# A change to a kernel

A Trainium2 kernel in Tile. Each change is traced through the code before it is run; then its result is given, and at the end why.

## The inputs

From the reference program:

~~~python
kernel_name = 'mk_cond_seq_d4_seqx_r4_8acaa7'
~~~

The reference program's inputs, by name, type and shape:

~~~text
x: float32 [16, 256, 256]
itok_B_0_15: int32 [16]
itok_B_34_63: int32 [16]
fside_Bx16xSxS_0: float32 [16, 16, 256, 256]
itok_B_0_2: int32 [16]
condB_dt: float32 [16]
mask_Bx1xSxS_bk0: bool [16, 1, 256, 256]
L0_cond_down_W: float32 [64, 256]
L0_cond_down_b: float32 [64]
L0_cond_up_W: float32 [256, 64]
L0_cond_up_b: float32 [256]
L0_cond_expert_W: float32 [16, 64, 64]
L0_cond_expert_b: float32 [16, 64]
L0_cond_domain_emb: float32 [16, 64]
L0_cond_ln_gamma: float32 [256]
L0_cond_ln_beta: float32 [256]
L1_cond_W_ada: float32 [256, 512]
L1_cond_b_ada: float32 [512]
L1_cond_Wq: float32 [256, 256]
L1_cond_bq: float32 [256]
L1_cond_Wk: float32 [256, 256]
L1_cond_bk: float32 [256]
L1_cond_Wv: float32 [256, 256]
L1_cond_bv: float32 [256]
L1_cond_Wo: float32 [256, 256]
L1_cond_bo: float32 [256]
L1_cond_W1: float32 [256, 1024]
L1_cond_b1: float32 [1024]
L1_cond_W2: float32 [1024, 256]
L1_cond_b2: float32 [256]
L1_cond_g2: float32 [256]
L1_cond_beta2: float32 [256]
L2_cond_w1_nr: float32 [256, 256]
L2_cond_b1_nr: float32 [256]
L2_cond_w2_nr: float32 [256, 256]
L2_cond_b2_nr: float32 [256]
L2_cond_w1_tsr: float32 [256, 256]
L2_cond_b1_tsr: float32 [256]
L2_cond_w2_tsr: float32 [256, 256]
L2_cond_b2_tsr: float32 [256]
L2_cond_w1_sr: float32 [256, 512]
L2_cond_b1_sr: float32 [512]
L2_cond_w2_sr: float32 [512, 256]
L2_cond_b2_sr: float32 [256]
L2_cond_w3_sr: float32 [256, 256]
L2_cond_b3_sr: float32 [256]
L2_cond_gamma: float32 [256]
L2_cond_beta: float32 [256]
L3_cond_A_grid: float32 [2, 256, 256]
L3_cond_B_grid: float32 [3, 256, 256]
~~~

## The kernel

This version passes the check below. Parts that the changes do not touch are left out, as marked.

~~~python
import math
from contextlib import ExitStack
import numpy as np
import concourse.bass as bass
import concourse.tile as tile
from concourse import mybir
from concourse._compat import with_exitstack
from concourse.masks import make_identity
F32 = mybir.dt.float32
BF16 = mybir.dt.bfloat16
I32 = mybir.dt.int32
U8 = mybir.dt.uint8
AF = mybir.ActivationFunctionType
ALU = mybir.AluOpType
PSUM = bass.MemoryType.PSUM
P = 128
B, S, D = 16, 256, 256
NC = S // P
E, A = 16, 64
H, HD = 16, 16
F = 1024
NF = F // P
EPS = 1e-5
MASKED = -(2.0**100)
TWO_PI = 2.0 * math.pi
def _two_pi_parts():
    parts, rest = [], TWO_PI
    for bits in (11, 11):
        unit = 2.0 ** (math.floor(math.log2(rest)) - bits + 1)
        parts.append(math.floor(rest / unit) * unit)
        rest -= parts[-1]
    return [*parts, float(np.float32(rest))]
def _stencils():
    g = np.zeros((S, S), np.float32)
    h = np.zeros((S, S), np.float32)
    for i in range(1, S - 1):
        g[i, i - 1], g[i, i + 1] = -0.5, 0.5
        h[i, i - 1], h[i, i], h[i, i + 1] = 0.5, -1.0, 0.5
    g[0, :3] = (-1.5, 2.0, -0.5)
    g[S - 1, S - 3 :] = (0.5, -2.0, 1.5)
    h[0, :4] = (1.0, -2.5, 2.0, -0.5)
    h[S - 1, S - 4 :] = (-0.5, 2.0, -2.5, 1.0)
    return np.ascontiguousarray(g.T), np.ascontiguousarray(h.T)
def _columns():
    half = D // 2
    step = np.float32(-math.log(10000.0) / (half - 1))
    c = np.zeros((P, 4), np.float32)
    c[:, 0] = np.exp(np.arange(half, dtype=np.float32) * step)
    even = (np.arange(P) // HD) % 2 == 0
    c[:, 1] = np.where(even, 1.0 / math.sqrt(HD), 0.0)
    c[:, 2] = np.where(even, 0.0, 1.0 / math.sqrt(HD))
    c[:, 3] = np.arange(P)
    return c
COLUMN, COLUMNS = {}, 0
# ... lines 55 to 70 left out
    COLUMN[_name] = (COLUMNS, COLUMNS + _n)
    COLUMNS += _n
class Flow:
    LAG = {"PE": 0.28, "DVE": 0.1, "ACT": 0.1, "POOL": 0.15}
    def __init__(self, banks):
        self.clock = dict.fromkeys(self.LAG, 0.0)
        self.chains = []
        self.after = self.spent = 0.0
        self.free_at = [0.0] * banks
        self.table = None
    def add(self, gen, at, per):
        self.chains.append([gen, (self.after, 1), at, 1.0 / per, None])
    def take(self):
        at = min(self.free_at)
        n = self.free_at.index(at)
        self.after = max(self.after, at)
        self.free_at[n] = math.inf
        return n
    def bank(self, n=1):
        return sorted(self.free_at)[n - 1]
    def use(self, engine, cost, after=0.0):
        end = max(self.clock[engine], self.after, after) + cost
        self.clock[engine] = end
        return end + self.LAG[engine]
    def pe(self, cost, after=0.0):
        self.spent += cost
        return self.use("PE", cost, after)
    def dve(self, cost, after=0.0):
        return self.use("DVE", cost, after)
    def act(self, cost, after=0.0, table=None):
        if table and table != self.table:
            self.table = table
            cost += 1.3
        return self.use("ACT", cost, after)
    def pool(self, cost, after=0.0):
        return self.use("POOL", cost, after)
    def start(self, chain):
        at, n = chain[1]
        return max(at, self.clock["PE"], self.bank(n) if n else 0.0)
    def run(self):
        while self.chains:
            open_ = [c for c in self.chains if c[4] is None or c[4]()]
            assert open_, "no chain can go on"
            now = self.clock["PE"] + 0.05
            ready = [c for c in open_ if self.start(c) <= now]
            if ready:
                c = min(ready, key=lambda c: c[2])
            else:
                c = min(open_, key=lambda c: (self.start(c), c[2]))
            self.after, self.spent = max(c[1][0], self.clock["PE"] if not ready else 0.0), 0.0
            got = next(c[0], None)
            c[2] += self.spent * c[3]
            if got is None:
                self.chains.remove(c)
            elif callable(got):
                c[4] = got
            else:
                c[4] = None
                c[1] = got if isinstance(got, tuple) else (got, 1)
@with_exitstack
def chain_kernel(ctx: ExitStack, tc: tile.TileContext, t: dict, out: bass.AP):
    nc = tc.nc
    ctx.enter_context(tc.manual_schedule())
    BANKS = 7
    flow = Flow(BANKS)
    const = ctx.enter_context(tc.tile_pool(name="const", bufs=1))
    pp = ctx.enter_context(tc.tile_pool(name="ps", bufs=1, space=PSUM))
    def fixed(name, shape, dtype=F32, pool=const):
        return pool.tile(shape, dtype, name=name, tag=name)
    def load(name, src, shape, dtype=F32, engine=None, pool=const):
        got = fixed(name, shape, dtype, pool)
        (engine or nc.scalar).dma_start(out=got, in_=src)
        return got
    def rows(v):
        return v.partition_broadcast(P)
    def chunked(w):
        return w.rearrange("(k p) n -> p k n", p=P)
    numbers = {}
    def misc(name, shape):
        numbers[name] = n = flow.take()
        return pp.tile(shape, F32, name=name, tag=f"m{n}")
    def free(name, at):
        flow.free_at[numbers.pop(name)] = at
        return at
    xp = ctx.enter_context(tc.tile_pool(name="xp", bufs=2))
    side = ctx.enter_context(tc.tile_pool(name="side", bufs=4))
    tok = load("tok", rows(t["tokens"]), [P, 3 * B], I32, nc.sync)
    w_down = load("w_down", chunked(t["down_W"]), [P, NC, A])
    cols = load("cols", t["columns"], [P, COLUMNS])
    def columns(name):
        return cols[:, COLUMN[name][0] : COLUMN[name][1]]
# ... lines 162 to 165 left out
    def load_x(b):
        xs[b] = xp.tile([P, NC, 2 * D], F32, name=f"x{b}", tag="x")
        nc.sync.dma_start(out=xs[b], in_=chunked(t["x"][b]))
# ... lines 169 to 171 left out
    wp = ctx.enter_context(tc.tile_pool(name="wp", bufs=2))
    hp = ctx.enter_context(tc.tile_pool(name="hp", bufs=4))
    w_ada = wp.tile([P, NC, 2 * D], F32, name="w_ada", tag="d_w", bufs=1)
    nc.scalar.dma_start(out=w_ada, in_=chunked(t["W_ada"]))
    smalls = hp.tile([P, NC * S], F32, name="smalls", tag="d_ln", bufs=1)
    used = [0]
    def small(shape=(P, B)):
        n = math.prod(shape[1:])
        got = smalls[:, used[0] : used[0] + n]
        used[0] += n
        return got.rearrange("p (i b) -> p i b", b=B) if len(shape) == 3 else got
# ... lines 183 to 186 left out
    def steer(name, tok, n):
        f = fixed(f"{name}_f", [P, B])
        nc.vector.tensor_copy(f, tok)
        clip = fixed(f"{name}_clip", [P, B])
        nc.vector.tensor_scalar(clip, f, 0.0, float(n - 1), ALU.max, ALU.min)
        clip_i = fixed(f"{name}_clip_i", [P, B], I32)
        nc.vector.tensor_copy(clip_i, clip)
        valid = fixed(f"{name}_valid", [P, B])
        nc.vector.tensor_tensor(valid, clip, f, ALU.is_equal)
        return clip, clip_i, valid
# ... lines 197 to 204 left out
    def load_expert(b):
        e = nc.sync.value_load(e_idx[0:1, b : b + 1], min_val=0, max_val=E - 1)
        w = xp.tile([A, A], F32, name=f"e_w{b}", tag="e_w")
        nc.sync.dma_start(out=w, in_=t["expert_W"][bass.ds(e, 1)].rearrange("e a o -> a (e o)"))
        keep = xp.tile([A, A], F32, name=f"e_k{b}", tag="e_k")
        nc.gpsimd.tensor_scalar(keep, ident[:A, :A], e_keep[:, b : b + 1], None, ALU.mult)
        e_ws[b] = w, keep
    load_expert(0)
    HB = 4
    sides = {}
    def load_side(m):
        b, g = divmod(m, 4)
        sides[m] = side.tile([P, HB * NC, S], F32, name=f"side{b}_{g}", tag="side")
        first = (g // 2) * (H // 2) + g % 2
        for i in range(HB):
            nc.sync.dma_start(
                out=sides[m][:, i * NC : (i + 1) * NC, :],
                in_=t["side"][b, first + 2 * i].rearrange("(c p) k -> p c k", p=P),
            )
# ... lines 224 to 253 left out
    def timestep():
        cosine = angle(0.25, math.pi / 2)
        for i, red in enumerate((sine, cosine)):
            nc.scalar.activation(emb[:, i, :], red, AF.Sin)
        nc.scalar.activation(th, emb, AF.Tanh, scale=0.5)
        flow.dve(1.8)
        flow.act(3.5)
# ... lines 261 to 263 left out
    wq, wk, wv = (w_qkv[:, :, i * D : (i + 1) * D] for i in range(3))
# ... lines 265 to 267 left out
    def load_mask(b):
        m8s[b] = wp.tile([P, NC, S], U8, name=f"m8_{b}", tag="m8", bufs=1)
        nc.sync.dma_start(out=m8s[b], in_=t["mask"][b, 0].rearrange("(c p) k -> p c k", p=P))
    def spread_mask(b):
        negs[b] = wp.tile([P, NC, S], BF16, name=f"neg{b}", tag="neg", bufs=2)
        nc.gpsimd.tensor_scalar(negs[b], m8s.pop(b), MASKED, None, ALU.mult)
        flow.pool(1.6)
# ... lines 275 to 278 left out
    def later(name, src, shape):
        return load(name, src, shape, engine=nc.sync)
    load_side(1)
    wo = later("wo", chunked(t["Wo"]), [P, NC, D])
    load_side(2)
    load_side(3)
    w1 = later("w1", chunked(t["W1"]), [P, NC, F])
    rows_b = later("rows_b", rows(t["rows_b"]), [P, 3 * D + B])
    b2, ln3_g, ln3_b = (rows_b[:, i * D : (i + 1) * D] for i in range(3))
# ... lines 288 to 291 left out
    grids = later("grids", chunked(t["grids"]), [P, NC, 7 * S])
    a0_g, a1_g, b0_g, b1_g, w_g, g_m, h_m = (grids[:, :, i * S : (i + 1) * S] for i in range(7))
    def take_stats(name, src, after):
        mv = xp.tile([P, NC, 2], F32, name=f"mv{name}", tag="mv", bufs=8)
        for c in range(NC):
            st = xp.tile([P, 6], F32, name=f"st{name}_{c}", tag="st", bufs=4)
            nc.vector.bn_stats(st, src[:, c, :])
            nc.vector.bn_aggr(mv[:, c, :], st)
        at = flow.dve(1.0, after)
        rs = xp.tile([P, NC], F32, name=f"rs{name}", tag="rs", bufs=8)
        nc.gpsimd.tensor_scalar(rs, mv[:, :, 1], EPS, None, ALU.add)
        nc.gpsimd.tensor_tensor(rs, rs, inv_sqrt, ALU.pow)
        nb = xp.tile([P, NC], F32, name=f"nb{name}", tag="nb", bufs=8)
        nc.gpsimd.tensor_tensor(nb, mv[:, :, 0], rs, ALU.mult)
        nc.gpsimd.tensor_scalar(nb, nb, -1.0, None, ALU.mult)
        return (mv, rs, nb), flow.pool(1.5, at)
    def normalized(dst, src, stat):
        mv, rs, nb = stat
        if flow.clock["DVE"] <= flow.clock["ACT"]:
            for c in range(NC):
                nc.vector.tensor_scalar(
                    dst[:, c, :], src[:, c, :], mv[:, c, 0:1], rs[:, c : c + 1], ALU.subtract, ALU.mult
                )
            return flow.dve(0.9)
        for c in range(NC):
            nc.scalar.activation(
                dst[:, c, :], src[:, c, :], AF.Identity, bias=nb[:, c : c + 1], scale=rs[:, c : c + 1]
            )
        return flow.act(0.95)
    def normalized_affine(dst, src, stat, gamma, beta, tmp, hurry=False):
        if hurry:
            mv, rs, _ = stat
            for c in range(NC):
                nc.vector.scalar_tensor_tensor(
                    tmp[:, c, :], src[:, c, :], mv[:, c, 0:1], gamma, ALU.subtract, ALU.mult
                )
                nc.vector.scalar_tensor_tensor(
                    dst[:, c, :], tmp[:, c, :], rs[:, c : c + 1], beta, ALU.mult, ALU.add
                )
            return flow.dve(2.1)
        at = normalized(tmp, src, stat)
        both = [P, NC, D]
        nc.gpsimd.tensor_tensor(tmp, tmp, gamma.unsqueeze(1).to_broadcast(both), ALU.mult)
        nc.gpsimd.tensor_tensor(dst, tmp, beta.unsqueeze(1).to_broadcast(both), ALU.add)
        return flow.pool(2.7, at)
    def transposed(ps, src):
        for k in range(NC):
            for c in range(NC):
                nc.tensor.transpose(
                    ps[:, k, c * P : (c + 1) * P], src[:, c, k * P : (k + 1) * P], ident
                )
        return flow.pe(0.44)
    def taken_up(dst, ps, after):
        if flow.clock["DVE"] + 0.7 <= flow.clock["ACT"] + 0.58:
            nc.vector.tensor_copy(dst, ps)
            return flow.dve(0.7, after)
        nc.scalar.copy(dst, ps)
        return flow.act(0.58, after)
    vas = [fixed(f"c_va{i}", [P, NC, H // 2, 4, HD]) for i in range(2)]
    hids = [fixed(f"hid{i}", [A + 1, S]) for i in range(2)]
    for h in hids:
        nc.gpsimd.memset(h[A : A + 1, :], 1.0)
    e_add = fixed("e_add", [A, B])
    ada = fixed("ada", [P, 4, B])
    done = set()
    ready, ys, stats2 = {}, {}, {}
    def expert_bias():
        ps_b = misc("ps_b", [A, B])
        nc.tensor.matmul(ps_b, e_rows[:, :A], e_hot_valid[:E], start=True, stop=False)
        nc.tensor.matmul(ps_b, e_rows[:, A:], e_hot[:E], start=False, stop=True)
        nc.vector.tensor_copy(e_add, ps_b)
        return free("ps_b", flow.dve(0.2, flow.pe(0.5)))
# ... lines 364 to 377 left out
    def prepare():
        for b in range(B):
            w, keep = e_ws.pop(b)
            nc.gpsimd.tensor_scalar(w, w, e_valid[:A, b : b + 1], None, ALU.mult)
            nc.gpsimd.tensor_tensor(w, w, keep, ALU.add)
            flow.pool(0.6)
            xx = xs.pop(b)
            x, xt = xx[:, :, :D], xx[:, :, D:]
            ps_h = misc(f"a_h{b}", [A, S])
            for k in range(NC):
                nc.tensor.matmul(ps_h, w_down[:, k, :], xt[:, k, :], start=k == 0, stop=k == NC - 1)
            h1 = xp.tile([A, S], F32, name=f"a_h1{b}", tag="a_h1", bufs=1)
# ... lines 390 to 400 left out
            nc.tensor.matmul(ps_e, w, h1, start=True, stop=True)
            h2 = hids[b % 2]
            nc.vector.tensor_scalar(h2[:A], ps_e, e_add[:, b : b + 1], None, ALU.add)
            yield free(f"a_e{b}", flow.dve(0.48, flow.pe(0.45)))
            ps_u = misc(f"a_u{b}", [P, NC, D])
            for c in range(NC):
                nc.tensor.matmul(ps_u[:, c, :], h2[:, c * P : (c + 1) * P], up, start=True, stop=True)
# ... lines 408 to 413 left out
            tmp = xp.tile([P, NC, D], F32, name=f"b_tmp{b}", tag="b_tmp", bufs=1)
# ... lines 415 to 419 left out
                for va in vas:
                    nc.gpsimd.memset(va, 0.0)
            yield at, 0
            ln = xp.tile([P, NC, D], F32, name=f"c_ln{b}", tag="c_ln", bufs=1)
            yield normalized(ln, x, stat)
            if b > 2:
                yield lambda: ("finish", b - 3) in done
            ps_t = misc(f"c_t{b}", [P, NC, S])
            at = transposed(ps_t, ln)
            x_t = wp.tile([P, NC, S], F32, name=f"c_xt{b}", tag="c_xt", bufs=3)
            for k in range(NC):
                nc.scalar.activation(
                    x_t[:, k, :],
                    ps_t[:, k, :],
                    AF.Identity,
                    bias=ada[:, 2 + k, b : b + 1],
                    scale=ada[:, k, b : b + 1],
                )
            yield free(f"c_t{b}", flow.act(0.95, at))
            def project(w, name):
                ps = misc(f"{name}{b}", [P, NC, S])
                for m in range(NC):
                    for k in range(NC):
                        nc.tensor.matmul(
                            ps[:, m, :],
                            w[:, k, m * P : (m + 1) * P],
                            x_t[:, k, :],
                            start=k == 0,
                            stop=k == NC - 1,
                        )
                return ps, flow.pe(1.75)
            if b > 1:
                yield lambda: ("scores", 4 * (b - 2) + 3) in done
            ps_q, at = project(wq, "c_q")
            qz = wp.tile([P, 2, NC, S], F32, name=f"c_qz{b}", tag="c_qz")
            for m in range(NC):
                nc.vector.tensor_scalar(
# ... lines 457 to 463 left out
                    bias=bqz[:, m : m + 1],
                    scale=columns("odd"),
                )
            free(f"c_q{b}", flow.act(0.95, flow.dve(1.0, at)))
            yield 0.0
            ps_k, at = project(wk, "c_k")
            k_t = wp.tile([P, NC, S], F32, name=f"c_kt{b}", tag="c_kt")
            for m in range(NC):
                nc.scalar.activation(k_t[:, m, :], ps_k[:, m, :], AF.Identity, bias=bk[:, m : m + 1])
            free(f"c_k{b}", flow.act(0.95, at))
            yield 0.0
            if b > 1:
                yield lambda: ("gather", 4 * (b - 2) + 3) in done
# ... lines 477 to 494 left out
                )
            sums = wp.tile([P, NC, H], F32, name=f"c_sum{b}", tag="c_sum")
            ready[b] = x_t, qz, k_t, va, sums
            at = free(f"c_v{b}", flow.dve(0.75, at))
            done.add(("prepare", b))
            yield at
    QUADS = [(b, half, par) for b in range(B) for half in range(2) for par in range(2)]
    HH = H // 2
    weights, turned, c_ts, ctxs = {}, {}, {}, {}
    PR = 6
    def add_mask(m):
        both = [P, HB, NC * S]
        nc.gpsimd.dma_start(
            out=sides[m].rearrange("p (h c) k -> p h (c k)", h=HB),
            in_=negs[m // 4].rearrange("p c k -> p (c k)").unsqueeze(1).to_broadcast(both),
            accum_op=ALU.add,
        )
        return flow.pool(1.2) + 9.0
    def weigh():
        masked = {}
        at = 0.0
        for m, (b, half, par) in enumerate(QUADS):
# ... lines 517 to 538 left out
            for i in range(4):
# ... lines 540 to 542 left out
                sc = hp.tile([P, NC, S], F32, name=f"c_sc{m}_{i}", tag="c_sc", bufs=2)
                mx = hp.tile([P, NC], F32, name=f"c_mx{m}_{i}", tag="c_mx")
                pr = hp.tile([P, NC, S], F32, name=f"c_pr{m}_{i}", tag="c_pr", bufs=PR)
                for c in range(NC):
# ... lines 547 to 553 left out
                        op1=ALU.min,
                        accum_out=mx[:, c : c + 1],
                    )
                    at = flow.dve(0.37, max(at, masked[m]))
                    nc.scalar.activation(
                        pr[:, c, :],
                        sc[:, c, :],
                        AF.Exp,
                        bias=mx[:, c : c + 1],
                        scale=-1.0,
                        accum_out=sums[:, c, h : h + 1],
                    )
                    out_ = flow.act(0.5, at, "exp")
                free(f"c_s{m}_{i}", at)
                flow.spent += 1.06
                weights[4 * m + i] = pr, out_
# ... lines 570 to 572 left out
                        if to % 4 == 0:
                            spread_mask(to // 4)
                        masked[to] = add_mask(to)
                if i == 3 and m + 4 < len(QUADS):
                    if m % 4 == 0:
                        load_mask(b + 1)
                    load_side(m + 4)
                yield at, 0
    def attend():
        for m, (b, half, par) in enumerate(QUADS):
            for i in range(4):
                n = 4 * m + i
                yield lambda: ("weigh", n) in done
                pr, at = weights.pop(n)
                yield at
                ps_p = misc(f"c_pt{n}", [P, NC, S])
                at = transposed(ps_p, pr)
                p_t = hp.tile([P, NC, S], F32, name=f"c_pts{n}", tag="c_pts", bufs=4)
                at = free(f"c_pt{n}", taken_up(p_t, ps_p, at))
                turned[i] = p_t
                done.add(("turn", n))
            if par == 0 and m >= 2:
                yield lambda: ("divide", m // 2 - 1) in done
            yield at, 0
            if par == 0:
                ctxs[b, half] = pp.tile([P, S], F32, name=f"c_c{b}_{half}", tag="c_c", bufs=1)
            ps_c, va = ctxs[b, half], ready[b][3]
            for k in range(NC):
                for i in range(4):
                    nc.tensor.matmul(
                        ps_c[32 * i : 32 * i + 32, :],
                        va[:, k, 4 * half + i, 2 * par : 2 * par + 2, :].rearrange("p e d -> p (e d)"),
                        turned[i][:, k, :],
                        start=par == 0 and k == 0,
                        stop=par == 1 and k == NC - 1,
                    )
            at = flow.pe(1.06)
            done.add(("gather", m))
            if par == 1:
                flow.add(divide(b, half), -9.0, 1e9)
            yield 0.0, 0
    def divide(b, half):
        x_t, _, _, _, sums = ready[b]
        ps_c = ctxs.pop((b, half))
        rec = hp.tile([P, NC, HH], F32, name=f"c_rec{b}_{half}", tag="c_rec", bufs=2)
        nc.vector.reciprocal(rec, sums[:, :, half * HH : (half + 1) * HH])
        spread = hp.tile([P, NC, HH, HD], F32, name=f"c_spr{b}_{half}", tag="c_spr", bufs=1)
        nc.scalar.copy(spread, rec.unsqueeze(3).to_broadcast([P, NC, HH, HD]))
        yield flow.act(0.45, flow.dve(0.2))
        ps_r = misc(f"c_r{b}_{half}", [P, NC, P])
        for c in range(NC):
            nc.tensor.transpose(ps_r[:, c, :], spread[:, c].rearrange("p h d -> p (h d)"), ident)
        over = hp.tile([P, S], F32, name=f"c_over{b}_{half}", tag="c_over", bufs=1)
        nc.scalar.copy(over, ps_r.rearrange("p c q -> p (c q)"))
        at = free(f"c_r{b}_{half}", flow.act(0.38, flow.pe(0.22)))
        if half == 0:
            c_ts[b] = hp.tile([P, NC, S], F32, name=f"c_cts{b}", tag="c_cts", bufs=1)
        c_t = c_ts[b]
        nc.vector.tensor_tensor(c_t[:, half, :], ps_c, over, ALU.mult)
        done.add(("divide", 2 * b + half))
        yield flow.dve(0.42, at)
        if half == 0:
            return
        ps_o = misc(f"c_o{b}", [P, NC, D])
        for c in range(NC):
            tok_ = slice(c * P, (c + 1) * P)
            for k in range(NC):
# ... lines 640 to 647 left out
                )
        at = flow.pe(2.6)
        del ready[b], c_ts[b]
        y = xp.tile([P, NC, D], F32, name=f"y{b}", tag="y", bufs=3)
        for c in range(NC):
            nc.vector.tensor_tensor(y[:, c, :], ps_o[:, c, :], bo, ALU.add)
        at = free(f"c_o{b}", flow.dve(0.75, at))
        stat, at = take_stats(f"2_{b}", y, at)
        ys[b], stats2[b] = y, (stat, at)
        done.add(("finish", b))
        yield at
    def feed():
        for b in range(B):
            yield lambda: ("finish", b) in done
            stat, at = stats2.pop(b)
            yield at, 0
            y = ys[b]
            ln = hp.tile([P, NC, D], F32, name=f"d_ln{b}", tag="d_ln", bufs=1)
            yield normalized(ln, y, stat)
            ps_t = misc(f"d_t{b}", [P, NC, S])
            at = transposed(ps_t, ln)
            h_t = hp.tile([P, NC, S], F32, name=f"d_ht{b}", tag="d_ht", bufs=1)
            for k in range(NC):
                nc.scalar.activation(
                    h_t[:, k, :], ps_t[:, k, :], AF.Identity, bias=ln2_b[:, k : k + 1], scale=ln2_g[:, k : k + 1]
                )
            for c in range(NC):
                nc.gpsimd.tensor_tensor(y[:, c, :], y[:, c, :], b2, ALU.add)
                flow.pool(0.85)
            yield free(f"d_t{b}", flow.act(0.95, at))
            us = []
            for j in range(NF // 2):
                ps_f = misc(f"d_f{b}_{j}", [P, 2, S])
                th = hp.tile([P, 2, S], F32, name=f"d_th{b}_{j}", tag="d_th", bufs=1)
                z = hp.tile([P, 2, S], F32, name=f"d_z{b}_{j}", tag="d_z", bufs=4)
# ... lines 683 to 690 left out
                            stop=k == NC - 1,
                        )
                at = flow.pe(1.75)
                on_act = flow.clock["DVE"] > flow.clock["ACT"] + 0.5
                for i in range(2):
                    f = 2 * j + i
                    if on_act:
                        nc.scalar.activation(z[:, i, :], ps_f[:, i, :], AF.Identity, bias=b1[:, f : f + 1])
                    else:
                        nc.vector.tensor_scalar(z[:, i, :], ps_f[:, i, :], b1[:, f : f + 1], None, ALU.add)
                at = free(f"d_f{b}_{j}", (flow.act if on_act else flow.dve)(0.96, at))
                nc.scalar.activation(th, z, AF.Tanh, scale=0.851)
                at = flow.act(0.65, at)
                us.append(z)
                yield at, 0
                nc.vector.scalar_tensor_tensor(z, th, 1.0, z, ALU.add, ALU.mult)
                at = flow.dve(0.85, at)
                yield 0.0
            yield at
            for c in range(NC):
# ... lines 711 to 718 left out
                    )
                at = flow.pe(3.45)
                nc.vector.scalar_tensor_tensor(y[:, c, :], ps_o, 0.5, y[:, c, :], ALU.mult, ALU.add)
                at = free(f"d_o{b}_{c}", flow.dve(0.42, at))
                if c:
                    ys[b] = y, at
                    done.add(("feed", b))
# ... lines 726 to 748 left out
    branch = {}
    def load_branch(b):
        ci = nc.sync.value_load(chosen["idx"][0:1, b : b + 1], min_val=0, max_val=2)
        w = wp.tile([P, NC, 2 * D], F32, name=f"d_w{b}", tag="d_w", bufs=1)
        nc.sync.dma_start(
            out=w, in_=t["W_branch"][bass.ds(ci, 1)].rearrange("e (k p) n -> p (e k) n", p=P)
        )
        b_out = wp.tile([P, D], F32, name=f"d_bout{b}", tag="d_bout", bufs=1)
        nc.sync.dma_start(
            out=b_out, in_=t["bl_branch"][bass.ds(ci, 1)].rearrange("e n -> (e n)").partition_broadcast(P)
        )
        branch[b] = w[:, :, :D], w[:, :, D:], b_out
    rim = fixed("rim", [P, 2 * NC, 2, 4])
    INNER, BEFORE, BEHIND = slice(1, S - 1), slice(0, S - 2), slice(2, S)
    def at_ends(g, n):
        return [g[:, :, 0:n], g[:, :, S - n : S]]
    def combine_grids():
        ends_a, ends_b, ends_w, ends_a0 = (at_ends(g, 4) for g in (a1_g, b1_g, w_g, a0_g))
        v = nc.vector
        for e in range(2):
            for i in range(4):
                j = 3 - i if e else i
                to = rim[:, :NC, e, j : j + 1]
                a = (1.5, -2.0, 0.5, 0.0)[i] * (-1.0 if e else 1.0)
                v.tensor_scalar(to, ends_b[e][:, :, j : j + 1], (1.0, -2.5, 2.0, -0.5)[i], None, ALU.mult)
                if a:
                    v.scalar_tensor_tensor(to, ends_a[e][:, :, j : j + 1], a, to, ALU.mult, ALU.add)
                to = rim[:, NC:, e, j : j + 1]
                w = (-1.5, 2.0, -0.5, 0.0)[i] * (-1.0 if e else 1.0)
                v.tensor_scalar(to, ends_w[e][:, :, j : j + 1], w, None, ALU.mult)
                if i == 0:
                    v.tensor_tensor(to, to, ends_a0[e][:, :, j : j + 1], ALU.subtract)
        v.tensor_scalar(w_g, w_g, 0.5, None, ALU.mult)
        nc.gpsimd.tensor_scalar(a0_g, a0_g, -1.0, None, ALU.mult)
        for g in (a1_g, b1_g):
            nc.gpsimd.tensor_scalar(g, g, 0.5, None, ALU.mult)
        v.tensor_tensor(b1_g, b1_g, a1_g, ALU.subtract)
        v.scalar_tensor_tensor(a1_g, a1_g, 2.0, b1_g, ALU.mult, ALU.add)
        flow.dve(6.0)
        flow.pool(5.0)
        return b1_g, a1_g
    def either(dst, a, b, op, after, part=1.0):
        slow = max(flow.clock["POOL"], after) + 1.33 * part
        fast = max(flow.clock["DVE"], after) + 0.62 * part
        if slow <= fast + 2.0:
            nc.gpsimd.tensor_tensor(dst, a, b, op)
            return flow.pool(1.33 * part, after)
        nc.vector.tensor_tensor(dst, a, b, op)
        return flow.dve(0.62 * part, after)
    def end():
        def wide(name):
            return hp.tile([P, NC, S], F32, name=name, tag="g", bufs=8)
        for b in range(B):
            yield lambda: ("feed", b) in done
            if b == 0:
                p_g, m_g = combine_grids()
                load_branch(0)
                c_valid, b1_sel = chosen["valid"], chosen["b1"]
            y, at = ys.pop(b)
# ... lines 808 to 814 left out
            nc.gpsimd.tensor_scalar(b_out, b_out, c_valid[:, b : b + 1], None, ALU.mult)
            for c in range(NC):
                nc.gpsimd.tensor_tensor(y[:, c, :], y[:, c, :], b_out, ALU.add)
                flow.pool(1.25)
            yield at
            hid = [wide(f"d_hid{b}_{j}") for j in range(2)]
            ps_f = misc(f"d_g{b}", [P, 2, S])
            def hidden(j, w):
                for m in range(NC):
                    for k in range(NC):
                        nc.tensor.matmul(
                            ps_f[:, m, :],
                            w[:, k, m * P : (m + 1) * P],
                            x_t[:, k, :],
                            start=k == 0,
                            stop=k == NC - 1,
                        )
                for m in range(NC):
                    bias = b1_sr[:, m : m + 1] if j else b1_sel[:, b, m : m + 1]
                    nc.scalar.activation(hid[j][:, m, :], ps_f[:, m, :], AF.Gelu, bias=bias)
            hidden(0, w_in)
            at = flow.act(0.95, flow.pe(1.75), "gelu")
            with tc.If(named == 2):
                hidden(1, w1_sr)
                for m in range(NC):
# ... lines 840 to 860 left out
                    )
            at = flow.pe(1.75)
            nc.vector.scalar_tensor_tensor(y, ps_o, c_valid[:, b : b + 1], y, ALU.mult, ALU.add)
            at = free(f"d_y{b}", flow.dve(0.75, at))
            stat, at = take_stats(f"3_{b}", y, at)
            if b + 1 < B:
                load_branch(b + 1)
            yield at, 0
            tmp = wide(f"e_tmp{b}")
            f = y
            yield normalized_affine(f, y, stat, ln3_g, ln3_b, tmp, b == B - 1)
# ... lines 872 to 876 left out
            both_ends = xp.tile([P, 2 * NC, 2, 4], F32, name=f"e_rim{b}", tag="e_rim", bufs=1)
# ... lines 878 to 905 left out
            at_b = either(b0, f, b0_g, ALU.mult, 0.0)
            at_t = either(t_[:, :, INNER], t_[:, :, INNER], a0[:, :, INNER], ALU.add, max(at_t, at_a))
            nc.vector.scalar_tensor_tensor(y_, y_, dt[:, b : b + 1], f, ALU.mult, ALU.add)
            flow.dve(0.87, at_y)
            yield max(at_t, at_b)
            o = wide(f"e_o{b}")
            for c in range(NC):
# ... lines 913 to 919 left out
                nc.vector.scalar_tensor_tensor(
                    o[:, c, :], ps_d, dt[:, b : b + 1], y_[:, c, :], ALU.mult, ALU.add
                )
                at = free(f"e_d{b}_{c}", flow.dve(0.48, at))
                if c:
                    nc.scalar.activation(o, o, AF.Relu)
                    flow.act(0.65, at)
                    nc.sync.dma_start(out=out[b].rearrange("(c p) d -> p c d", p=P), in_=o)
                yield 0.0
    flow.add(prepare(), -1.35, 7.95)
    flow.add(weigh(), 0.0, 21.2)
    flow.add(attend(), 0.5, 11.3)
    flow.add(feed(), 1.6, 14.35)
    flow.add(end(), 2.65, 7.8)
    flow.run()
def _arrays(inputs):
    v = {k: np.asarray(a) for k, a in inputs.items()}
    l0, l1, l2, l3 = (
        {k[len(p) :]: a for k, a in v.items() if k.startswith(p)} for p in (f"L{i}_cond_" for i in range(4))
    )
    def cols(a):
        return a.reshape(-1, P).T
    c = np.zeros((P, COLUMNS), np.float32)
    def put(name, a):
        c[:, COLUMN[name][0] : COLUMN[name][1]] = a
    own = _columns()
    for i, n in enumerate(("freq", "even", "odd", "number")):
        put(n, own[:, i : i + 1])
    for n in ("b_ada", "bq", "bk", "b1", "g2", "beta2"):
        put(n, cols(l1[n]))
    put("b1_sr", cols(l2["b1_sr"][D:]))
    put("b2_sr", cols(l2["b2_sr"]))
    put("b1_branch", np.concatenate([cols(a) for a in (l2["b1_nr"], l2["b1_tsr"], l2["b1_sr"][:D])], 1))
    c[:A, COLUMN["down_b"][0]] = l0["down_b"]
    g, h = _stencils()
    a_grid, b_grid = l3["A_grid"], l3["B_grid"]
    arrays = {
        "tokens": np.concatenate([v["itok_B_0_15"], v["itok_B_34_63"], v["itok_B_0_2"]]),
        "x": np.concatenate([v["x"], v["x"].transpose(0, 2, 1)], 2),
        "side": v["fside_Bx16xSxS_0"],
        "mask": v["mask_Bx1xSxS_bk0"],
        "columns": c,
        "down_W": l0["down_W"].T,
        "up": np.concatenate([l0["up_W"].T, l0["up_b"][None]]),
        "expert_W": l0["expert_W"].transpose(0, 2, 1),
        "expert_rows": np.concatenate([l0["expert_b"], l0["domain_emb"]], 1),
        "rows_a": np.concatenate([l0["ln_gamma"], l0["ln_beta"], l1["bv"], l1["bo"]]),
        "rows_b": np.concatenate([l1["b2"], l2["gamma"], l2["beta"], v["condB_dt"]]),
        **{k: l1[k] for k in ("W_ada", "Wo", "W1", "W2")},
        "W_qkv": np.concatenate([l1["Wq"], l1["Wk"], l1["Wv"]], 1),
        "W_branch": np.stack(
            [
                np.concatenate(w, 1)
                for w in (
                    (l2["w1_nr"], l2["w2_nr"]),
                    (l2["w1_tsr"], l2["w2_tsr"]),
                    (l2["w1_sr"][:, :D], l2["w3_sr"]),
                )
            ]
        ),
        "bl_branch": np.stack([l2["b2_nr"], l2["b2_tsr"], l2["b3_sr"]]),
        "w_sr": np.concatenate([l2["w1_sr"][:, D:], l2["w2_sr"]]),
        "grids": np.concatenate([*a_grid, *b_grid, g, h], 1),
    }
    return {k: np.ascontiguousarray(a) for k, a in arrays.items()}
def kernel(**inputs):
# ... lines 986 to 989 left out
    t = {
        k: nc.dram_tensor(f"in_{k}", a.shape, mybir.dt.from_np(a.dtype), kind="ExternalInput").ap()
        for k, a in arrays.items()
    }
    out = nc.dram_tensor("out", (B, S, D), F32, kind="ExternalOutput").ap()
# ... lines 995 to 999 left out
~~~

## The check

Each version is built for the chip and then run in the instruction-level simulator with its race detector on. The run must end, and the outputs must be finite and agree with the reference within bounds. A version can fail by a data race, a semaphore race, a deadlock, NaN or inf, wrong values, a read of memory that it has not written, or a refusal by the build. The simulator fills memory that was never written with NaN and refuses most reads of bytes that still belong to an earlier tile. Tile gives a tile its slot at its first write; tiles of one tag take their slots in the order in which the code first writes them, while other ready work may be reordered; a deadlock over slots is found when the kernel is built. The race detector takes semaphore waits and drains, with what follows from them, as order. Queue order serves between TensorE's matmuls and transposes, except in the row-tile case below; on another engine it does not order a compute instruction's write after an earlier compute instruction's read, whatever the distance. It also counts as data races, when nothing orders them, two engines on one PSUM bank and 32-partition quadrant, reads included; two matmuls from different row tiles of one tiling mode into one bank and quadrant; and two Pool instructions in which different Q7 cores both read or both write the same 16 partitions, the cores being counted from each operand's start partition. A wait on an engine's compute instruction covers its earlier compute instructions. Most reads of SBUF or PSUM bytes last written under another tensor's name are refused, padding included.

## Change 1, to the kernel above

~~~diff
--- before.py
+++ after.py
@@ -71,7 +71,7 @@
     COLUMN[_name] = (COLUMNS, COLUMNS + _n)
     COLUMNS += _n
 class Flow:
-    LAG = {"PE": 0.28, "DVE": 0.1, "ACT": 0.1, "POOL": 0.15}
+    LAG = {"PE": 0.28, "DVE": 0.15, "ACT": 0.15, "POOL": 0.15}
     def __init__(self, banks):
         self.clock = dict.fromkeys(self.LAG, 0.0)
         self.chains = []
@@ -152,8 +152,9 @@
     def free(name, at):
         flow.free_at[numbers.pop(name)] = at
         return at
+    SIDES = 3
     xp = ctx.enter_context(tc.tile_pool(name="xp", bufs=2))
-    side = ctx.enter_context(tc.tile_pool(name="side", bufs=4))
+    side = ctx.enter_context(tc.tile_pool(name="side", bufs=SIDES))
     tok = load("tok", rows(t["tokens"]), [P, 3 * B], I32, nc.sync)
     w_down = load("w_down", chunked(t["down_W"]), [P, NC, A])
     cols = load("cols", t["columns"], [P, COLUMNS])
@@ -297,14 +298,14 @@
             st = xp.tile([P, 6], F32, name=f"st{name}_{c}", tag="st", bufs=4)
             nc.vector.bn_stats(st, src[:, c, :])
             nc.vector.bn_aggr(mv[:, c, :], st)
-        at = flow.dve(1.0, after)
+        at = flow.dve(1.06, after)
         rs = xp.tile([P, NC], F32, name=f"rs{name}", tag="rs", bufs=8)
         nc.gpsimd.tensor_scalar(rs, mv[:, :, 1], EPS, None, ALU.add)
         nc.gpsimd.tensor_tensor(rs, rs, inv_sqrt, ALU.pow)
         nb = xp.tile([P, NC], F32, name=f"nb{name}", tag="nb", bufs=8)
         nc.gpsimd.tensor_tensor(nb, mv[:, :, 0], rs, ALU.mult)
         nc.gpsimd.tensor_scalar(nb, nb, -1.0, None, ALU.mult)
-        return (mv, rs, nb), flow.pool(1.5, at)
+        return (mv, rs, nb), flow.pool(1.65, at)
     def normalized(dst, src, stat):
         mv, rs, nb = stat
         if flow.clock["DVE"] <= flow.clock["ACT"]:
@@ -312,12 +313,12 @@
                 nc.vector.tensor_scalar(
                     dst[:, c, :], src[:, c, :], mv[:, c, 0:1], rs[:, c : c + 1], ALU.subtract, ALU.mult
                 )
-            return flow.dve(0.9)
+            return flow.dve(0.65)
         for c in range(NC):
             nc.scalar.activation(
                 dst[:, c, :], src[:, c, :], AF.Identity, bias=nb[:, c : c + 1], scale=rs[:, c : c + 1]
             )
-        return flow.act(0.95)
+        return flow.act(0.97)
     def normalized_affine(dst, src, stat, gamma, beta, tmp, hurry=False):
         if hurry:
             mv, rs, _ = stat
@@ -342,11 +343,11 @@
                 )
         return flow.pe(0.44)
     def taken_up(dst, ps, after):
-        if flow.clock["DVE"] + 0.7 <= flow.clock["ACT"] + 0.58:
+        if flow.clock["DVE"] + 0.6 <= flow.clock["ACT"] + 0.56:
             nc.vector.tensor_copy(dst, ps)
-            return flow.dve(0.7, after)
+            return flow.dve(0.6, after)
         nc.scalar.copy(dst, ps)
-        return flow.act(0.58, after)
+        return flow.act(0.56, after)
     vas = [fixed(f"c_va{i}", [P, NC, H // 2, 4, HD]) for i in range(2)]
     hids = [fixed(f"hid{i}", [A + 1, S]) for i in range(2)]
     for h in hids:
@@ -354,7 +355,7 @@
     e_add = fixed("e_add", [A, B])
     ada = fixed("ada", [P, 4, B])
     done = set()
-    ready, ys, stats2 = {}, {}, {}
+    ready, ys, stats2, lns, hts, stats3 = {}, {}, {}, {}, {}, {}
     def expert_bias():
         ps_b = misc("ps_b", [A, B])
         nc.tensor.matmul(ps_b, e_rows[:, :A], e_hot_valid[:E], start=True, stop=False)
@@ -380,7 +381,7 @@
             w, keep = e_ws.pop(b)
             nc.gpsimd.tensor_scalar(w, w, e_valid[:A, b : b + 1], None, ALU.mult)
             nc.gpsimd.tensor_tensor(w, w, keep, ALU.add)
-            flow.pool(0.6)
+            flow.pool(0.85)
             xx = xs.pop(b)
             x, xt = xx[:, :, :D], xx[:, :, D:]
             ps_h = misc(f"a_h{b}", [A, S])
@@ -401,7 +402,7 @@
             nc.tensor.matmul(ps_e, w, h1, start=True, stop=True)
             h2 = hids[b % 2]
             nc.vector.tensor_scalar(h2[:A], ps_e, e_add[:, b : b + 1], None, ALU.add)
-            yield free(f"a_e{b}", flow.dve(0.48, flow.pe(0.45)))
+            yield free(f"a_e{b}", flow.dve(0.4, flow.pe(0.45)))
             ps_u = misc(f"a_u{b}", [P, NC, D])
             for c in range(NC):
                 nc.tensor.matmul(ps_u[:, c, :], h2[:, c * P : (c + 1) * P], up, start=True, stop=True)
@@ -420,12 +421,21 @@
                 for va in vas:
                     nc.gpsimd.memset(va, 0.0)
             yield at, 0
-            ln = xp.tile([P, NC, D], F32, name=f"c_ln{b}", tag="c_ln", bufs=1)
-            yield normalized(ln, x, stat)
+            if b > 1:
+                yield lambda: ("turned", b - 2) in done
+            ln = xp.tile([P, NC, D], F32, name=f"c_ln{b}", tag="c_ln", bufs=2)
+            lns[b] = ln, normalized(ln, x, stat)
+            done.add(("normal", b))
+    def project():
+        for b in range(B):
+            yield lambda: ("normal", b) in done
+            ln, at = lns.pop(b)
+            yield at
             if b > 2:
                 yield lambda: ("finish", b - 3) in done
             ps_t = misc(f"c_t{b}", [P, NC, S])
             at = transposed(ps_t, ln)
+            done.add(("turned", b))
             x_t = wp.tile([P, NC, S], F32, name=f"c_xt{b}", tag="c_xt", bufs=3)
             for k in range(NC):
                 nc.scalar.activation(
@@ -435,8 +445,8 @@
                     bias=ada[:, 2 + k, b : b + 1],
                     scale=ada[:, k, b : b + 1],
                 )
-            yield free(f"c_t{b}", flow.act(0.95, at))
-            def project(w, name):
+            yield free(f"c_t{b}", flow.act(0.9, at))
+            def through(w, name):
                 ps = misc(f"{name}{b}", [P, NC, S])
                 for m in range(NC):
                     for k in range(NC):
@@ -450,7 +460,7 @@
                 return ps, flow.pe(1.75)
             if b > 1:
                 yield lambda: ("scores", 4 * (b - 2) + 3) in done
-            ps_q, at = project(wq, "c_q")
+            ps_q, at = through(wq, "c_q")
             qz = wp.tile([P, 2, NC, S], F32, name=f"c_qz{b}", tag="c_qz")
             for m in range(NC):
                 nc.vector.tensor_scalar(
@@ -464,13 +474,13 @@
                     bias=bqz[:, m : m + 1],
                     scale=columns("odd"),
                 )
-            free(f"c_q{b}", flow.act(0.95, flow.dve(1.0, at)))
+            free(f"c_q{b}", flow.act(0.9, flow.dve(0.91, at)))
             yield 0.0
-            ps_k, at = project(wk, "c_k")
+            ps_k, at = through(wk, "c_k")
             k_t = wp.tile([P, NC, S], F32, name=f"c_kt{b}", tag="c_kt")
             for m in range(NC):
                 nc.scalar.activation(k_t[:, m, :], ps_k[:, m, :], AF.Identity, bias=bk[:, m : m + 1])
-            free(f"c_k{b}", flow.act(0.95, at))
+            free(f"c_k{b}", flow.act(0.73, at))
             yield 0.0
             if b > 1:
                 yield lambda: ("gather", 4 * (b - 2) + 3) in done
@@ -495,7 +505,7 @@
                 )
             sums = wp.tile([P, NC, H], F32, name=f"c_sum{b}", tag="c_sum")
             ready[b] = x_t, qz, k_t, va, sums
-            at = free(f"c_v{b}", flow.dve(0.75, at))
+            at = free(f"c_v{b}", flow.dve(0.67, at))
             done.add(("prepare", b))
             yield at
     QUADS = [(b, half, par) for b in range(B) for half in range(2) for par in range(2)]
@@ -509,7 +519,7 @@
             in_=negs[m // 4].rearrange("p c k -> p (c k)").unsqueeze(1).to_broadcast(both),
             accum_op=ALU.add,
         )
-        return flow.pool(1.2) + 9.0
+        return flow.pool(1.0) + 9.0
     def weigh():
         masked = {}
         at = 0.0
@@ -554,7 +564,7 @@
                         op1=ALU.min,
                         accum_out=mx[:, c : c + 1],
                     )
-                    at = flow.dve(0.37, max(at, masked[m]))
+                    at = flow.dve(0.34, max(at, masked[m]))
                     nc.scalar.activation(
                         pr[:, c, :],
                         sc[:, c, :],
@@ -563,7 +573,7 @@
                         scale=-1.0,
                         accum_out=sums[:, c, h : h + 1],
                     )
-                    out_ = flow.act(0.5, at, "exp")
+                    out_ = flow.act(0.49, at, "exp")
                 free(f"c_s{m}_{i}", at)
                 flow.spent += 1.06
                 weights[4 * m + i] = pr, out_
@@ -618,19 +628,19 @@
         nc.vector.reciprocal(rec, sums[:, :, half * HH : (half + 1) * HH])
         spread = hp.tile([P, NC, HH, HD], F32, name=f"c_spr{b}_{half}", tag="c_spr", bufs=1)
         nc.scalar.copy(spread, rec.unsqueeze(3).to_broadcast([P, NC, HH, HD]))
-        yield flow.act(0.45, flow.dve(0.2))
+        yield flow.act(0.39, flow.dve(0.17))
         ps_r = misc(f"c_r{b}_{half}", [P, NC, P])
         for c in range(NC):
             nc.tensor.transpose(ps_r[:, c, :], spread[:, c].rearrange("p h d -> p (h d)"), ident)
         over = hp.tile([P, S], F32, name=f"c_over{b}_{half}", tag="c_over", bufs=1)
         nc.scalar.copy(over, ps_r.rearrange("p c q -> p (c q)"))
-        at = free(f"c_r{b}_{half}", flow.act(0.38, flow.pe(0.22)))
+        at = free(f"c_r{b}_{half}", flow.act(0.39, flow.pe(0.22)))
         if half == 0:
             c_ts[b] = hp.tile([P, NC, S], F32, name=f"c_cts{b}", tag="c_cts", bufs=1)
         c_t = c_ts[b]
         nc.vector.tensor_tensor(c_t[:, half, :], ps_c, over, ALU.mult)
         done.add(("divide", 2 * b + half))
-        yield flow.dve(0.42, at)
+        yield flow.dve(0.34, at)
         if half == 0:
             return
         ps_o = misc(f"c_o{b}", [P, NC, D])
@@ -648,15 +658,15 @@
                 )
         at = flow.pe(2.6)
         del ready[b], c_ts[b]
-        y = xp.tile([P, NC, D], F32, name=f"y{b}", tag="y", bufs=3)
+        y = xp.tile([P, NC, D], F32, name=f"y{b}", tag="y", bufs=4)
         for c in range(NC):
             nc.vector.tensor_tensor(y[:, c, :], ps_o[:, c, :], bo, ALU.add)
-        at = free(f"c_o{b}", flow.dve(0.75, at))
+        at = free(f"c_o{b}", flow.dve(0.67, at))
         stat, at = take_stats(f"2_{b}", y, at)
         ys[b], stats2[b] = y, (stat, at)
         done.add(("finish", b))
         yield at
-    def feed():
+    def enter():
         for b in range(B):
             yield lambda: ("finish", b) in done
             stat, at = stats2.pop(b)
@@ -664,17 +674,26 @@
             y = ys[b]
             ln = hp.tile([P, NC, D], F32, name=f"d_ln{b}", tag="d_ln", bufs=1)
             yield normalized(ln, y, stat)
+            if b > 1:
+                yield lambda: ("widen", b - 2) in done
             ps_t = misc(f"d_t{b}", [P, NC, S])
             at = transposed(ps_t, ln)
-            h_t = hp.tile([P, NC, S], F32, name=f"d_ht{b}", tag="d_ht", bufs=1)
+            h_t = hp.tile([P, NC, S], F32, name=f"d_ht{b}", tag="d_ht", bufs=2)
             for k in range(NC):
                 nc.scalar.activation(
                     h_t[:, k, :], ps_t[:, k, :], AF.Identity, bias=ln2_b[:, k : k + 1], scale=ln2_g[:, k : k + 1]
                 )
             for c in range(NC):
                 nc.gpsimd.tensor_tensor(y[:, c, :], y[:, c, :], b2, ALU.add)
-                flow.pool(0.85)
-            yield free(f"d_t{b}", flow.act(0.95, at))
+                flow.pool(0.7)
+            hts[b] = h_t, free(f"d_t{b}", flow.act(0.9, at))
+            done.add(("enter", b))
+    def feed():
+        for b in range(B):
+            yield lambda: ("enter", b) in done
+            h_t, at = hts.pop(b)
+            y = ys[b]
+            yield at
             us = []
             for j in range(NF // 2):
                 ps_f = misc(f"d_f{b}_{j}", [P, 2, S])
@@ -691,6 +710,8 @@
                             stop=k == NC - 1,
                         )
                 at = flow.pe(1.75)
+                if j == NF // 2 - 1:
+                    done.add(("widen", b))
                 on_act = flow.clock["DVE"] > flow.clock["ACT"] + 0.5
                 for i in range(2):
                     f = 2 * j + i
@@ -698,13 +719,13 @@
                         nc.scalar.activation(z[:, i, :], ps_f[:, i, :], AF.Identity, bias=b1[:, f : f + 1])
                     else:
                         nc.vector.tensor_scalar(z[:, i, :], ps_f[:, i, :], b1[:, f : f + 1], None, ALU.add)
-                at = free(f"d_f{b}_{j}", (flow.act if on_act else flow.dve)(0.96, at))
+                at = free(f"d_f{b}_{j}", (flow.act if on_act else flow.dve)(0.75 if on_act else 0.79, at))
                 nc.scalar.activation(th, z, AF.Tanh, scale=0.851)
-                at = flow.act(0.65, at)
+                at = flow.act(0.54, at)
                 us.append(z)
                 yield at, 0
                 nc.vector.scalar_tensor_tensor(z, th, 1.0, z, ALU.add, ALU.mult)
-                at = flow.dve(0.85, at)
+                at = flow.dve(0.62, at)
                 yield 0.0
             yield at
             for c in range(NC):
@@ -719,7 +740,7 @@
                     )
                 at = flow.pe(3.45)
                 nc.vector.scalar_tensor_tensor(y[:, c, :], ps_o, 0.5, y[:, c, :], ALU.mult, ALU.add)
-                at = free(f"d_o{b}_{c}", flow.dve(0.42, at))
+                at = free(f"d_o{b}_{c}", flow.dve(0.34, at))
                 if c:
                     ys[b] = y, at
                     done.add(("feed", b))
@@ -797,11 +818,10 @@
         return flow.dve(0.62 * part, after)
     def end():
         def wide(name):
-            return hp.tile([P, NC, S], F32, name=name, tag="g", bufs=8)
+            return hp.tile([P, NC, S], F32, name=name, tag="h", bufs=3)
         for b in range(B):
             yield lambda: ("feed", b) in done
             if b == 0:
-                p_g, m_g = combine_grids()
                 load_branch(0)
                 c_valid, b1_sel = chosen["valid"], chosen["b1"]
             y, at = ys.pop(b)
@@ -815,7 +835,7 @@
             nc.gpsimd.tensor_scalar(b_out, b_out, c_valid[:, b : b + 1], None, ALU.mult)
             for c in range(NC):
                 nc.gpsimd.tensor_tensor(y[:, c, :], y[:, c, :], b_out, ALU.add)
-                flow.pool(1.25)
+                flow.pool(0.9)
             yield at
             hid = [wide(f"d_hid{b}_{j}") for j in range(2)]
             ps_f = misc(f"d_g{b}", [P, 2, S])
@@ -833,7 +853,7 @@
                     bias = b1_sr[:, m : m + 1] if j else b1_sel[:, b, m : m + 1]
                     nc.scalar.activation(hid[j][:, m, :], ps_f[:, m, :], AF.Gelu, bias=bias)
             hidden(0, w_in)
-            at = flow.act(0.95, flow.pe(1.75), "gelu")
+            at = flow.act(0.75, flow.pe(1.75), "gelu")
             with tc.If(named == 2):
                 hidden(1, w1_sr)
                 for m in range(NC):
@@ -861,10 +881,20 @@
                     )
             at = flow.pe(1.75)
             nc.vector.scalar_tensor_tensor(y, ps_o, c_valid[:, b : b + 1], y, ALU.mult, ALU.add)
-            at = free(f"d_y{b}", flow.dve(0.75, at))
+            at = free(f"d_y{b}", flow.dve(0.78, at))
             stat, at = take_stats(f"3_{b}", y, at)
             if b + 1 < B:
                 load_branch(b + 1)
+            stats3[b] = y, stat, at
+            done.add(("branch", b))
+    def step():
+        def wide(name):
+            return hp.tile([P, NC, S], F32, name=name, tag="g", bufs=8)
+        yield lambda: ("branch", 0) in done
+        p_g, m_g = combine_grids()
+        for b in range(B):
+            yield lambda: ("branch", b) in done
+            y, stat, at = stats3.pop(b)
             yield at, 0
             tmp = wide(f"e_tmp{b}")
             f = y
@@ -906,7 +936,7 @@
             at_b = either(b0, f, b0_g, ALU.mult, 0.0)
             at_t = either(t_[:, :, INNER], t_[:, :, INNER], a0[:, :, INNER], ALU.add, max(at_t, at_a))
             nc.vector.scalar_tensor_tensor(y_, y_, dt[:, b : b + 1], f, ALU.mult, ALU.add)
-            flow.dve(0.87, at_y)
+            flow.dve(0.63, at_y)
             yield max(at_t, at_b)
             o = wide(f"e_o{b}")
             for c in range(NC):
@@ -920,17 +950,20 @@
                 nc.vector.scalar_tensor_tensor(
                     o[:, c, :], ps_d, dt[:, b : b + 1], y_[:, c, :], ALU.mult, ALU.add
                 )
-                at = free(f"e_d{b}_{c}", flow.dve(0.48, at))
+                at = free(f"e_d{b}_{c}", flow.dve(0.4, at))
                 if c:
                     nc.scalar.activation(o, o, AF.Relu)
-                    flow.act(0.65, at)
+                    flow.act(0.54, at)
                     nc.sync.dma_start(out=out[b].rearrange("(c p) d -> p c d", p=P), in_=o)
                 yield 0.0
-    flow.add(prepare(), -1.35, 7.95)
+    flow.add(prepare(), -1.75, 2.25)
+    flow.add(project(), -0.95, 5.7)
     flow.add(weigh(), 0.0, 21.2)
     flow.add(attend(), 0.5, 11.3)
-    flow.add(feed(), 1.6, 14.35)
-    flow.add(end(), 2.65, 7.8)
+    flow.add(enter(), 1.5, 0.44)
+    flow.add(feed(), 1.7, 13.9)
+    flow.add(end(), 2.8, 3.95)
+    flow.add(step(), 3.5, 3.5)
     flow.run()
 def _arrays(inputs):
     v = {k: np.asarray(a) for k, a in inputs.items()}
~~~

### Trace

1. The diff in order.
- `LAG` and many `flow.*` costs change. These are Python numbers that steer emission order.
- The pool `side` goes from `bufs=4` to `SIDES = 3`.
- New dicts `lns`, `hts`, `stats3` are added.
- `prepare` splits: the new chain `project` starts at the transpose, `c_ln` gets 2 slots, and the flags `normal` and `turned` are new. The inner `project` becomes `through`.
- `y` goes to `bufs=4`.
- `feed` splits: `enter` writes `d_ln` and `d_ht` (now 2 slots), and the flags `enter` and `widen` are new.
- `end` splits: its `wide` now uses tag `h` with 3 slots. `step` uses tag `g` with 8, calls `combine_grids`, and waits on the flag `branch`.
- `flow.add` lines get new offsets and costs.

2. Space. One `side` slot is `HB*NC*S*4` = 4·2·256·4 = 8192 bytes per partition. Removed: 8192. Added: `c_ln` 2048, `d_ht` 2048, `y` 2048, tag `h` 3·2048 = 6144, together 12288. The net growth is 4096 bytes. The full total cannot be formed from the printed lines, so a space refusal is only a possibility.

3. `c_ln`, two slots. `prepare(b)` for b > 1 yields until `("turned", b - 2)`, and `done.add(("turned", b))` follows `transposed(ps_t, ln)`. So when `c_ln2` is first written, the readers of `c_ln0` have already been emitted. For b = 15 the flag is 13, set by `project`. Could `project` wait on `prepare` in a circle? `normal` b-2 precedes `turned` b-2, so no circle arises. This closes at the yield.

4. `d_ht`, two slots. `enter(2)` yields until `("widen", 0)`, set in `feed` at `j == NF // 2 - 1`, after the last matmul that takes `h_t`. `feed(0)` needs only `enter` 0. `d_ln` stays single, and its readers, the transposes, come before the next write in the same chain. Closed.

5. Dictionary hand-over. `lns[b]`, `hts[b]` and `stats3[b]` are each set before their flag, and each consumer yields on that flag. `y = ys[b]` in `feed` comes after `enter`, which leaves `ys[b]` in place. `p_g, m_g` are now bound in `step`. The lines using them are left out, and nothing rests on those.

6. `y`, four slots. The `per` values in the `flow.add` lines before `flow.run()` are about what a batch adds to `flow.spent`, so offsets are in batches. `divide(b)` writes `y(b)` near b+1.5. `step`, at offset 3.5, finishes batch b-4 near b+0.5. The last reader of the old `y` comes about one batch earlier. No flag enforces it, but the pacing supports it. Tag `h`: two `hid` tiles per batch leave one slot for whatever the left-out lines of `end` take.

7. `side`, three slots. The printed callers are `load_side(1)`, `load_side(2)`, `load_side(3)` at start, and in `weigh` `load_side(m + 4)` under `if i == 3 and m + 4 < len(QUADS)`. The tile for m = 0 must be loaded too, since `load_side` is the only printed writer of `sides`. The diff touches none of these calls. So four `side` tiles are first written before any chain runs: 0, 1 and 2 take the three slots, and `side0_3` must have the slot of `side0_0`.

8. When is `side0_0` released? Its last accessors are quad 0's reads in `weigh` and the accumulating DMA of `add_mask(0)`. The quad's reads are emitted only in `flow.run()`, after `load_side(3)`. The context is `tc.manual_schedule()`, so code order is the order to expect. The slot is wanted at an instruction that stands before every instruction that could free it. Can the sync queue simply sit and let the others catch up? That needs quad 0 to depend on nothing behind `load_side(3)` on sync.

9. Behind it on `nc.sync` stand `w1`, `rows_b`, `grids`, then the run-time loads, among them `load_expert`, `load_x`, `load_mask(b + 1)`, `load_side(m + 4)`, `load_branch`, and the output stores. `prepare` starts at -1.75 and goes on to batch 1 without a yield after `done.add(("normal", b))`, so batch 1 begins ahead of `weigh` at 0.0. It does `e_ws.pop(1)`, and `nc.tensor.matmul(ps_e, w, h1, ...)` reads that weight. Only `load_expert(0)` is printed ahead of the side loads. Where expert 1 is loaded is in left-out lines. If it is inside `prepare`, the PE waits on `e_w1`, sync waits on `side0_0`, and quad 0's score matmuls stand behind that PE wait: a closed circle.

10. Middle trip. At the end of quad m = 5, `load_side(9)` wants slot 9 mod 3 = 0, held by side 6, whose readers belong to quad 6, not yet emitted. With four slots, side 9 took slot 1, held by side 5, whose reads had just been emitted. So `m + 4` matches four slots and is one too far ahead for three. The last trip, m = 59, wants the slot of side 60 for side 63. Every load is therefore written ahead of its slot's last reader.

11. Could the overlap instead give a race or stale data? Tile grants the slot only after release, so the old bytes are not overwritten early. The fault is a wait, not corruption. The other splits in this code gate first writes by flags (`turned`, `widen`, `finish`); `load_side` has no such gate.

12. Weighing. The splits into `project`, `enter` and `step` hold by their flags. The deciding fault is `SIDES = 3` against a prefetch distance of four: first met at `load_side(3)`, before any work is emitted, and met again for each quad. Whether the builder could delay that load while later work proceeds is the one uncertainty. The forecast is a deadlock over slots of the tag `side`, found when the kernel is built. A space refusal is second and less likely.

Verdict before the run: it deadlocks (chance of passing: 13 in 100).

### Result

The version deadlocked.

~~~text
DeadlockException: Deadlock detected!
Tile side2_3_1338 (needed by I-1339, InstDMACopy from kernel.py::221) is waiting for a slot of tag 'side' of pool 'side' (bufs=3); all of that tag's slots are held by side2_0_911, side2_1_1077, side2_2_1213.
If the tiles on a line above must be live at the same time, raise bufs= for their tag or give some of them another tag.
  line 1028, in kernel: with tile.TileContext(nc) as tc:
~~~

## Trying a fix

Step 10 found this. Quad 7 calls `load_side(m + 4)` for `side2_3`, tile 11, while `side2_0`, `side2_1` and `side2_2`, tiles 8 to 10, hold all three slots; quad 8's reads follow. Loads need distance `SIDES`, at the start and in `weigh`.

~~~diff
--- before.py
+++ after.py
@@ -283,5 +283,4 @@
     wo = later("wo", chunked(t["Wo"]), [P, NC, D])
     load_side(2)
-    load_side(3)
     w1 = later("w1", chunked(t["W1"]), [P, NC, F])
     rows_b = later("rows_b", rows(t["rows_b"]), [P, 3 * D + B])
@@ -584,8 +583,8 @@
                             spread_mask(to // 4)
                         masked[to] = add_mask(to)
-                if i == 3 and m + 4 < len(QUADS):
-                    if m % 4 == 0:
+                if i == 3 and m + SIDES < len(QUADS):
+                    if m % 4 == 0 and b + 1 < B:
                         load_mask(b + 1)
-                    load_side(m + 4)
+                    load_side(m + SIDES)
                 yield at, 0
     def attend():
~~~

Each `side` load now follows the last reads of the quad whose slot it takes. The wider bound admits m = 60, so `b + 1 < B` keeps `load_mask(16)` out. The main risk is the left-out choice of `to`: a mask add three quads ahead before the load would find no entry in `sides`; two ahead is likely and safe. Another slot fault in tag `y` or `h` may have been hidden. Chance of passing: 77 in 100.

The patched version passed the check.

The pass confirms that a load distance equal to the slot count ends the deadlock, and the patch cures it; the patched version was not run on a chip. The prefetch reaches one quad less far. `SIDES = 4` would give back the saved slot. "Each `side` load" is too wide: the first three take free slots. That `to` is likely two ahead was a guess at left-out lines. The two hunks were tested only together.

## Why change 1 failed

A tile of a tag needs a free slot, and a slot comes back only after its holder's last access. In the passing kernel the tag `side` had four slots, so the load at the end of a quad took the slot of the tile whose reads `weigh` had just emitted. That match of count and distance was the only printed protection; no flag gates `load_side`.

The message shows the wait, not why the next quad could not go on. Something that its reads need must itself have stood behind the load, on the sync queue or on another queue that waits for it; no printed line names it.

On a chip. The build stops while the instructions are being ordered, so no program exists and nothing reaches a chip.

The trace in hindsight. Steps 7, 8 and 10 decided it: three slots against a distance of four.

Step 12, "first met at `load_side(3)`", is false as the place of the deadlock: the build named a load of batch 2, so the earlier loads got their slots.

Step 9's circle through `e_w1` and quad 0 rested on left-out lines and is not what stopped the build.

Step 11, "The other splits in this code gate first writes by flags", is false for `y`: `divide` has no flag for its four slots, as step 6 said. The same holds for "hold by their flags" in step 12, as far as it covers the split into `step`, which reads `y` late. The patched version passed with that pacing alone.

Step 10, "Every load", is too wide: the loads of tiles 0 to 2 took free slots.

The patched version also fitted in space with the growth of 4096 bytes that step 2 counted, and no second slot fault showed.

To carry over. When a change lowers the slot count of a prefetched tag, recount the prefetch distance in the loop and the loads issued before it: here a load placed after quad m's reads waits only for reads already emitted if it reaches no further than tile m + bufs. A load that reaches further is safe only if nothing that the slot's last reads need stands behind it; the earlier loads at distance four did get their slots. Then check what else stands under the loop's bound, since a shorter distance lets it run for more quads.
